# A change to a kernel

A Trainium2 kernel in raw Bass. Each change is traced through the code before it is run; then its result is given, and at the end why.

## The inputs

From the reference program:

~~~python
kernel_name = 'mk_metaformer_d1_conv_nchw256_r4_a75ec5'
_drawn_inputs = setup_inputs
def setup_inputs(seed: int=0):
    np.random.seed(seed)
    _w = jnp.asarray
    def _rec_inputs():
        import jax
        import jax.numpy as jnp
        _gk = jax.random.key(seed)
        x = 7.22e-05 + 1 * jax.random.normal(jax.random.fold_in(_gk, 1), (8, 64, 16, 16), jnp.float32)
        return x
    x = _rec_inputs()
    def _L0_conv_setup():
        import jax, jax.numpy as jnp
        import numpy as np
        key = jax.random.key(seed)
        ks = jax.random.split(key, 7)
        B, C, H, W = (8, 64, 16, 16)
        Ck, Cv, Co = (32, 32, 64)
        s = lambda fan_in: 1.0 / np.sqrt(fan_in)
        return {'x': jax.random.normal(ks[0], (B, C, H, W), dtype=jnp.float32), 'w_kq': jax.random.normal(ks[1], (Ck, C), dtype=jnp.float32) * s(C), 'b_kq': jax.random.normal(ks[2], (Ck,), dtype=jnp.float32) * s(C), 'w_v': jax.random.normal(ks[3], (Cv, C), dtype=jnp.float32) * s(C), 'b_v': jax.random.normal(ks[4], (Cv,), dtype=jnp.float32) * s(C), 'w_o': jax.random.normal(ks[5], (Co, Cv), dtype=jnp.float32) * s(Cv), 'b_o': jax.random.normal(ks[6], (Co,), dtype=jnp.float32) * s(Cv)}
    _L0_conv_all = _L0_conv_setup()
    _L0_conv_in = {k: v for k, v in _L0_conv_all.items() if k in ('w_kq', 'b_kq', 'w_v', 'b_v', 'w_o', 'b_o')}
    del _L0_conv_all
    def _L0_ffn_setup():
        import jax, jax.numpy as jnp
        import numpy as np
        N_EXPERTS = 8
        TOP_K = 2
        key = jax.random.key(seed)
        ks = jax.random.split(key, 5)
        B, T, C, E, H = (8, 512, 64, 8, 682)
        scale = 1.0 / np.sqrt(C)
        return {'x': jax.random.normal(ks[0], (B, T, C), dtype=jnp.float32), 'router_w': jax.random.normal(ks[1], (E, C), dtype=jnp.float32) * scale, 'w1': jax.random.normal(ks[2], (E, H, C), dtype=jnp.float32) * scale, 'w2': jax.random.normal(ks[3], (E, C, H), dtype=jnp.float32) * (1.0 / np.sqrt(H)), 'w3': jax.random.normal(ks[4], (E, H, C), dtype=jnp.float32) * scale}
    _L0_ffn_all = _L0_ffn_setup()
    _L0_ffn_in = {k: v for k, v in _L0_ffn_all.items() if k in ('router_w', 'w1', 'w2', 'w3')}
    del _L0_ffn_all
    return {'x': x, 'L0_conv_w_kq': _L0_conv_in['w_kq'], 'L0_conv_b_kq': _L0_conv_in['b_kq'], 'L0_conv_w_v': _L0_conv_in['w_v'], 'L0_conv_b_v': _L0_conv_in['b_v'], 'L0_conv_w_o': _L0_conv_in['w_o'], 'L0_conv_b_o': _L0_conv_in['b_o'], 'L0_ffn_router_w': _L0_ffn_in['router_w'], 'L0_ffn_w1': _L0_ffn_in['w1'], 'L0_ffn_w2': _L0_ffn_in['w2'], 'L0_ffn_w3': _L0_ffn_in['w3']}
def setup_inputs(seed=0):
    import zlib
    import numpy as np
    out = dict(_drawn_inputs(seed))
    spreads = {}
    factors = {'L0_conv_b_kq': 4.796}
    for name, (base, spread) in spreads.items():
        noise = np.random.default_rng([zlib.crc32(name.encode()), seed]).standard_normal(out[name].shape)
        drawn = base * np.exp(spread * noise) if base else spread * noise
        out[name] = jnp.asarray(drawn.astype(out[name].dtype))
    for name, factor in factors.items():
        out[name] = (out[name] * factor).astype(out[name].dtype)
    return out
~~~

## The kernel

This version passes the check below. Parts that the changes do not touch are left out, as marked.

~~~python
from contextlib import ExitStack
import concourse.bass as bass
from concourse import mybir
F32 = mybir.dt.float32
BF16 = mybir.dt.bfloat16
I32 = mybir.dt.int32
U32 = mybir.dt.uint32
ALU = mybir.AluOpType
ACT = mybir.ActivationFunctionType
AX = mybir.AxisListType
B, C, N = 8, 64, 256
CK = 32
E, H = 8, 682
K_TOP = 2
P = 128
TILES = B * N // P
BLK = 512
TPB = N // P
QUARTERS = 4
EPS = (1e-6, 1e-5)
GROUPS = ((0, 2), (2, 4), (4, 8), (8, 12), (12, 16))
GROUP_OF = (0, 1, 2, 2, 3, 3, 4, 4)
# ... lines 23 to 33 stand in the diff
OPENED = (0, 8, 16, NS)
# ... lines 35 to 53 stand in the diff
        def sb(name, shape, dt=F32):
# ... lines 55 to 61 stand in the diff
        before = sb("before", [P, P], BF16)
        ones = sb("ones", [P, P], BF16)
        carry = sb("carry", [P, B + 1, E], BF16)
        order = sb("order", [P, E])
# ... lines 66 to 68 left out
        slot_at = sb("slot_at", [P, NS])
        slot_no = sb("slot_no", [P, 1])
        zeros = sb("zeros", [P, ZW])
        y_row = sb("y_row", [P, NS], I32)
        weights = sb("weights", [P, WSLOTS, WW])
# ... lines 74 to 119 left out
        passed = sb("passed", [P, NS, E - 1])
        starts = sb("starts", [P, NS, E - 1])
        owner = sb("owner", [P, NS])
        first = sb("first", [P, NS])
        of_owner = sb("of_owner", [P, NS, E])
        starts_e = sb("starts_e", [P, NS, E])
        owned = sb("owned", [P, NS])
        row_at = sb("row_at", [P, NS])
# ... lines 128 to 140 stand in the diff
        result = sb("result", [P, B, P])
        wk, wr_in, bk = proj[:, 0:CK], proj[:, CK:CK + E], proj[0:CK, CK + E:]
        wv_x, wo_x = vo[:, 0:C + 1], vo[:, C + 1:]
        x_loaded = [sem("x_loaded_first"), sem("x_loaded_rest")]
        consts_loaded = sem("consts_loaded")
        ident_zeroed, ident_made = sem("ident_zeroed"), sem("ident_made")
        center_made, rows_set = sem("center_made"), sem("rows_set")
        products_done, products_copied = sem("products_done"), sem("products_copied")
        bias_logits_done, wu_ready = sem("bias_logits_done"), sem("wu_ready")
        ones_made, tables_made = sem("ones_made"), sem("tables_made")
        zeros_made, xs_cleared = sem("zeros_made"), sem("xs_cleared")
        dve_step = sem("dve_step")
        moments_ready, variance_ready = sem("moments_ready"), sem("variance_ready")
        rstd_ready, scale_ready = sem("rstd_ready"), sem("scale_ready")
        xn_ready = sem("xn_ready")
        xT_done, xT_ready = sem("xT_done"), sem("xT_ready")
        kq_done, kq_ready = sem("kq_done"), sem("kq_ready")
        u_done, u_ready = sem("u_done"), sem("u_ready")
        x_logits_ready = sem("x_logits_ready")
        sim_done, max_ready, probs_ready = sem("sim_done"), sem("max_ready"), sem("probs_ready")
        probsT_done, probsT_ready = sem("probsT_done"), sem("probsT_ready")
        attn_done, sum_inverted, t_ready = sem("attn_done"), sem("sum_inverted"), sem("t_ready")
        moments_t_ready, tn_ready = sem("moments_t_ready"), sem("tn_ready")
        chosen_ready, taken_ready = sem("chosen_ready"), sem("taken_ready")
        rank_done, rank_read, pos_ready = sem("rank_done"), sem("rank_read"), sem("pos_ready")
        carry_ready, counts_ready = sem("carry_ready"), sem("counts_ready")
        dispatched = [sem(f"dispatched{p}") for p in range(PHASES)]
        variance_t_ready, rstd_t_ready = sem("variance_t_ready"), sem("rstd_t_ready")
        shifted, exponents, gates_ready = sem("shifted"), sem("exponents"), sem("gates_ready")
# ... lines 170 to 176 stand in the diff
        y_copied, y_turned, y_out_ready = sem("y_copied"), sem("y_turned"), sem("y_out_ready")
        y_scattered = [sem(f"y_scattered{i}") for i in range(RING)]
        y_loaded = [sem(f"y_loaded{q}") for q in range(QUARTERS)]
        y_weighted, summed = sem("y_weighted"), sem("summed")
        result_turned, result_ready = sem("result_turned"), sem("result_ready")
# ... lines 182 to 209 stand in the diff
        def store(engine, q, h):
            engine.wait_ge(result_ready, q + 1)
            engine.dma_start(out[:, images(q), P * h:P * (h + 1)],
                             result[C * h:C * (h + 1), images(q), :]).then_inc(stored, 16)
        block = ctx.enter_context(nc.Block())
        @block.sync
        def _(sp):
            early = (slice(0, 4), slice(4, TILES))
            sp.dma_start(x_sb[:, early[0], E:], x_tok[:, early[0], :]).then_inc(x_loaded[0], 16)
            sp.dma_start(vo[0:CK, :], value_output).then_inc(consts_loaded, 16)
            sp.dma_start(vo[CK:CK + 1, C + 1:], b_o).then_inc(consts_loaded, 16)
            sp.dma_start(proj[:], projections).then_inc(consts_loaded, 16)
            sp.dma_start(x_sb[:, early[1], E:], x_tok[:, early[1], :]).then_inc(x_loaded[1], 16)
            sp.wait_ge(zeros_made, 1)
            for q in range(QUARTERS):
                part = xs[E * CAP // QUARTERS * q:E * CAP // QUARTERS * (q + 1), :]
# ... lines 226 to 264 stand in the diff
            all_scattered(sp)
            for q in range(0, QUARTERS, 2):
                load_results(sp, q)
            for q in range(QUARTERS):
                store(sp, q, 0)
            sp.wait_ge(stored, 16 * 2 * QUARTERS)
        @block.gpsimd
        def _(pool):
# ... lines 273 to 289 left out
            def scatter_row(n):
                b, at = divmod(n, TPB * K_TOP)
                if at == 0:
                    pool.wait_ge(pos_ready, b + 1)
                    pool.wait_ge(tn_ready, b + 1)
                    if b == 0:
                        pool.wait_ge(xs_cleared, 16 * QUARTERS)
                nc.gpsimd.indirect_dma_start(
# ... lines 298 to 304 stand in the diff
                nc.gpsimd.indirect_dma_start(
                    ys, bass.IndirectOffsetOnAxis(ap=y_row[:, j:j + 1], axis=0),
                    y_out[:, i % RING, h, :], None).then_inc(y_scattered[i % RING], 16)
            nc.gpsimd.memset(ident[:], 0.0).then_inc(ident_zeroed, 1)
            nc.gpsimd.memset(zeros[:], 0.0).then_inc(zeros_made, 1)
            nc.gpsimd.memset(neg_half[:], -0.5).then_inc(ident_made, 1)
            pool.wait_ge(ident_zeroed, 1)
            nc.gpsimd.affine_select(out=ident[:], in_=ident[:], compare_op=ALU.not_equal, fill=1.0, base=0,
                                    pattern=[[-1, P]], channel_multiplier=1).then_inc(ident_made, 1)
            pool.wait_ge(ident_made, 2)
# ... lines 315 to 320 stand in the diff
            inverse_deviation(2)
            pool.wait_ge(ones_made, 2)
            nc.gpsimd.affine_select(out=before[:], in_=ones[:], compare_op=ALU.is_gt, fill=0.0, base=0,
                                    pattern=[[1, P]], channel_multiplier=-1).then_inc(tables_made, 1)
            count_up(xrows[:].bitcast(I32)[:, :, :, ID], [[K_TOP, TILES], [1, K_TOP]], 0, TILES * K_TOP)
            count_up(base[:], [[CAP, E]], 0, 0)
            count_up(steps_sub[:], [[SUB, MOST]], SUB, 0)
            inverse_deviation(3)
            for p in range(PHASES):
                count_up(slot_at[:, OPENED[p]:OPENED[p + 1]], [[SUB, OPENED[p + 1] - OPENED[p]]], 0, 0)
            count_up(slot_no[:], [[1, 1]], 0, 1)
            count_up(y_row[:], [[SUB, NS]], PARK, 1)
            nc.gpsimd.affine_select(out=upto[:], in_=upto[:], compare_op=ALU.is_ge, fill=0.0, base=0,
                                    pattern=[[1, E], [-1, E]], channel_multiplier=0).then_inc(tables_made, 1)
# ... lines 335 to 359 stand in the diff
            def normalise(b):
                act.wait_ge(scale_ready, 2 * (GROUP_OF[b] + 1))
                for t in range(TPB * b, TPB * (b + 1)):
                    ins = nc.scalar.activation(xn[:, t, :], x_sb[:, t, E:], ACT.Identity,
                                               bias=shift_x[:, t:t + 1], scale=rstd[:, t:t + 1])
                ins.then_inc(xn_ready, 1)
            def xT_copy(b):
# ... lines 367 to 369 left out
                nc.scalar.copy(xT[0:C, b % 2, :], T_BANK[0:C, 0:N]).then_inc(xT_ready, 1)
# ... lines 371 to 410 left out
            for b in range(B):
# ... lines 412 to 417 left out
                if b + 2 < B:
                    exponentials(b + 2)
                if b + 3 == B:
                    nc.scalar.preload_act_table(ACT.Silu)
                if b + 4 < B:
                    normalise(b + 4)
            def columns(i):
# ... lines 425 to 456 stand in the diff
            all_scattered(act)
            for q in range(1, QUARTERS, 2):
                load_results(act, q)
# ... lines 460 to 468 left out
        def _(dve):
            steps = [0]
            def chain(ins):
                steps[0] += 1
                ins.then_inc(dve_step, 1)
                dve.wait_ge(dve_step, steps[0])
            def x_statistics(g):
                for t in range(*GROUPS[g]):
                    ins = nc.vector.bn_stats(parts[:, 0, t, :], x_sb[:, t, E:])
                chain(ins)
                for t in range(*GROUPS[g]):
                    ins = nc.vector.bn_aggr(moments[:, t, :], parts[:, 0, t, :])
                ins.then_inc(moments_ready, 1)
            def scales(g):
                part = slice(*GROUPS[g])
                dve.wait_ge(rstd_ready, g + 1)
                nc.vector.scalar_tensor_tensor(out=shift_x[:, part], in0=moments[:, part, 0], scalar=-1.0, in1=rstd[:, part],
                                               op0=ALU.mult, op1=ALU.mult).then_inc(scale_ready, 1)
                nc.vector.tensor_tensor(std[:, part], variance[:, part], rstd[:, part], ALU.mult).then_inc(scale_ready, 1)
            def x_logits(b):
                dve.wait_ge(u_ready, b + 1)
                dve.wait_ge(scale_ready, 2 * (GROUP_OF[b] + 1))
                nc.vector.tensor_tensor(x_sb[:, tiles(b), 0:E], u_sb[:, tiles(b), TX + 1:],
                                        std[:, tiles(b)].unsqueeze(2).to_broadcast([P, TPB, E]),
                                        ALU.mult).then_inc(x_logits_ready, 1)
# ... lines 494 to 497 left out
            def residual(b):
# ... lines 499 to 503 left out
                for i in range(TPB):
                    ins = nc.vector.scalar_tensor_tensor(out=rows[:, TPB * b + i, 0:TX], in0=o[:, i, 0:TX],
                                                         scalar=inv_sum[:, b, i:i + 1], in1=x_sb[:, TPB * b + i, :],
                                                         op0=ALU.mult, op1=ALU.add)
                ins.then_inc(t_ready, 1)
            def choose(b):
                dve.wait_ge(t_ready, b + 1)
                if b == 0:
                    dve.wait_ge(tables_made, TABLES)
                for t in range(TPB * b, TPB * (b + 1)):
                    ins = nc.vector.max(out=sorted8[:, t, :], in_=rows[:, t, 0:E])
                chain(ins)
                for t in range(TPB * b, TPB * (b + 1)):
                    ins = nc.vector.max_index(out=index8[:, t, :], in_max=sorted8[:, t, :], in_values=rows[:, t, 0:E])
# ... lines 518 to 526 left out
            def t_statistics(b):
                for t in range(TPB * b, TPB * (b + 1)):
                    ins = nc.vector.bn_stats(parts[:, 1, t, :], rows[:, t, E:TX])
                chain(ins)
                for t in range(TPB * b, TPB * (b + 1)):
                    ins = nc.vector.bn_aggr(moments_t[:, t, :], parts[:, 1, t, :])
                ins.then_inc(moments_t_ready, 1)
            def normalise_t(b):
# ... lines 535 to 537 left out
                for t in range(TPB * b, TPB * (b + 1)):
                    ins = nc.vector.tensor_scalar(xrows[:, t, :, 0:C], rows[:, t:t + 1, E:TX].to_broadcast([P, K_TOP, C]),
                                                  moments_t[:, t, 0:1], rstd_t[:, t:t + 1], ALU.subtract, ALU.mult)
                ins.then_inc(tn_ready, 1)
# ... lines 542 to 549 left out
            def positions(b):
                dve.wait_ge(rank_done, b + 1)
                rank = RANK_BANK[:, 0:TPB * E].rearrange("p (t e) -> p t e", e=E)
# ... lines 553 to 563 left out
            def subtiles_of_experts(p):
                dve.wait_ge(counts_ready, p + 1)
                last = p == PHASES - 1
                dims = [P, E, MOST]
                chain(nc.vector.scalar_tensor_tensor(out=over[:], in0=taken_by[:, p, :].unsqueeze(2).to_broadcast(dims),
                                                     scalar=float(SUB - 1) if last else 0.0,
                                                     in1=steps_sub[:].unsqueeze(1).to_broadcast(dims),
                                                     op0=ALU.add, op1=ALU.is_ge))
                chain(nc.vector.tensor_reduce(full[:], over[:], AX.X, ALU.add))
                if p > 0:
                    chain(nc.vector.tensor_tensor(full[:], full[:], used[:, p - 1, :], ALU.subtract))
                chain(nc.vector.tensor_tensor(upto_full[:], upto[:], full[:].unsqueeze(1).to_broadcast([P, E, E]),
                                              ALU.mult))
                chain(nc.vector.tensor_reduce(ends[:], upto_full[:], AX.X, ALU.add))
            def owners_of_slots(p):
                own = slice(OPENED[p], OPENED[p + 1])
# ... lines 580 to 590 left out
            def rows_of_slots(p):
                own = slice(OPENED[p], OPENED[p + 1])
                n = OPENED[p + 1] - OPENED[p]
                all_e = [P, n, E]
                if p == 0:
                    nc.vector.scalar_tensor_tensor(out=table[:, 1, own], in0=owner[:, own], scalar=float(CAP),
                                                   in1=row_at[:, own], op0=ALU.mult, op1=ALU.add).then_inc(table_ready, 1)
# ... lines 598 to 608 left out
            def used_up(p):
                chain(nc.vector.tensor_scalar(given[:], ends[:], float(OPENED[p + 1] - OPENED[p]), None, ALU.min))
                before_ = slice(0, E - 1)
                if p == 0:
                    chain(nc.vector.tensor_copy(used[:, p, :], given[:]))
                else:
                    chain(nc.vector.tensor_tensor(used[:, p, :], used[:, p - 1, :], given[:], ALU.add))
                chain(nc.vector.tensor_tensor(used[:, p, 1:], used[:, p, 1:], given[:, before_], ALU.subtract))
            def occupancy(p):
                own = slice(OPENED[p], OPENED[p + 1])
# ... lines 619 to 633 left out
            def weigh():
# ... lines 635 to 640 left out
                nc.vector.tensor_tensor(gates[:], expo[:, :, 0:K_TOP], share[:].unsqueeze(2).to_broadcast([P, TILES, K_TOP]),
                                        ALU.mult).then_inc(gates_ready, 1)
# ... lines 643 to 648 left out
            nc.vector.tensor_scalar(center[:], ident[0:C, 0:C], 1.0 / C, None, ALU.subtract).then_inc(center_made, 1)
# ... lines 650 to 653 left out
            nc.vector.tensor_copy(wuT[:], bank[0][0:C, 0:C + 1]).then_inc(products_copied, 1)
            nc.vector.tensor_copy(wr[:], bank[0][0:C, 2 * C:2 * C + E]).then_inc(products_copied, 1)
            nc.vector.tensor_copy(wu_x[0:C, TX + 1:], bank[0][0:C, 2 * C:2 * C + E]).then_inc(wu_ready, 1)
            nc.vector.tensor_copy(wu_x[:, E:TX], bank[0][0:C + 1, 3 * C:4 * C]).then_inc(wu_ready, 1)
            scales(0)
            dve.wait_ge(bias_logits_done, 1)
            nc.vector.tensor_copy(wu_x[:, 0:E], bank[1][0:C + 1, 0:E]).then_inc(wu_ready, 1)
# ... lines 661 to 667 left out
            row_max(1)
            x_logits(1)
            scales(3)
# ... lines 671 to 684 stand in the diff
                else:
                    dve.wait_ge(keep_ready, 1)
# ... lines 687 to 694 stand in the diff
                t_statistics(b)
                carry_on(b)
                if b + 3 < B:
                    x_logits(b + 3)
                positions(b)
                normalise_t(b)
                if b + 1 == KNOWN[0]:
# ... lines 702 to 723 stand in the diff
                if (i, s) == (0, 0):
# ... lines 725 to 752 stand in the diff
                dve.wait_ge(y_loaded[q], 16)
                nc.vector.tensor_tensor(weighted[:, quarter(q), :, :], y_in[:, quarter(q), :, :],
                                        gates[:, quarter(q), :].unsqueeze(3).to_broadcast([P, TILES // QUARTERS, K_TOP, C]),
                                        ALU.mult).then_inc(y_weighted, 1)
# ... lines 757 to 760 left out
        def _(pe):
            def transpose_x(b):
# ... lines 763 to 765 left out
                for i in range(TPB):
                    ins = nc.tensor.transpose(T_BANK[0:C, P * i:P * (i + 1)], xn[:, TPB * b + i, :], ident[:])
                ins.then_inc(xT_done, 1)
# ... lines 769 to 773 left out
            def value_out(b):
                if b >= 1:
                    pe.wait_ge(u_ready, b)
                for i in range(TPB):
                    ins = nc.tensor.matmul(U_BANK[:, UX * i:UX * (i + 1)], xT[:, b % 2, P * i:P * (i + 1)], wu_x[:],
                                           start=True, stop=True)
                ins.then_inc(u_done, 1)
            def similarity(b):
# ... lines 782 to 784 left out
                for i in range(2):
                    ins = nc.tensor.matmul(S_BANK[b % 2][:, N * i:N * (i + 1)], kq[:, b % 3, P * i:P * (i + 1)],
                                           kq[:, b % 3, :], start=True, stop=True)
                ins.then_inc(sim_done, 1)
            def transpose_probs(b):
# ... lines 790 to 792 left out
                for i in range(2):
                    for j in range(2):
                        ins = nc.tensor.transpose(PT_BANK[:, N * j + P * i:N * j + P * (i + 1)],
                                                  probs[:, b % 2, i, P * j:P * (j + 1)], ident[:])
                ins.then_inc(probsT_done, 1)
            def attend(b):
                pe.wait_ge(probsT_ready, b + 1)
                pe.wait_ge(u_ready, b + 1)
                if b >= 1:
                    pe.wait_ge(t_ready, b)
                for i in range(2):
                    for j in range(2):
                        ins = nc.tensor.matmul(O_BANK[:, (TX + 1) * i:(TX + 1) * (i + 1)],
                                               probsT[:, b % 2, j, P * i:P * (i + 1)], u_sb[:, 2 * b + j, 0:TX + 1],
                                               start=(j == 0), stop=(j == 1))
                ins.then_inc(attn_done, 1)
            def rank(b):
                if b == 0:
                    pe.wait_ge(tables_made, TABLES)
                else:
                    pe.wait_ge(rank_read, b)
                    pe.wait_ge(carry_ready, b)
                pe.wait_ge(taken_ready, b + 1)
                nc.tensor.matmul(RANK_BANK[:, 0:TPB * E], before[:], taken[:, tiles(b), :], start=True, stop=False)
                nc.tensor.matmul(RANK_BANK[:, E:TPB * E], ones[:], taken[:, TPB * b, :], start=False, stop=False)
                if b + 1 in KNOWN:
                    sums = RANK_BANK[:, TPB * E:(TPB + 1) * E]
                    for t in range(TPB * b, TPB * (b + 1)):
                        nc.tensor.matmul(sums, ones[:], taken[:, t, :], start=False, stop=False)
                    nc.tensor.matmul(sums, ones[:], carry[:, b, :], start=False, stop=False)
                nc.tensor.matmul(RANK_BANK[:, 0:TPB * E], ones[:], carry[:, b:b + 1, :].to_broadcast([P, TPB, E]),
                                 start=False, stop=True).then_inc(rank_done, 1)
# ... lines 825 to 829 left out
            nc.tensor.matmul(bank[0][0:C, 2 * C:2 * C + E], center[:], wr_in, start=True, stop=True).then_inc(products_done, 1)
# ... lines 831 to 833 left out
            nc.tensor.matmul(bank[1][0:C + 1, 0:E], wuT[:], wr[:], start=True, stop=True).then_inc(bias_logits_done, 1)
# ... lines 835 to 845 left out
            for b in range(B - 1):
# ... lines 847 to 849 left out
                if b + 2 < B:
                    similarity(b + 2)
                if b + 3 < B:
                    key_query(b + 3)
                    value_out(b + 3)
                if b + 1 < B:
# ... lines 856 to 905 stand in the diff
                if i >= 1:
# ... lines 907 to 936 stand in the diff
                    nc.tensor.matmul(bank[b // 2][C * h:C * (h + 1), at:at + P], rows[:, TPB * b + h, E:TX], ident[:],
                                     start=(b % 2 == 0), stop=False)
            for q in range(QUARTERS):
                pe.wait_ge(summed, q + 1)
                for b in range(2 * q, 2 * (q + 1)):
                    at = P * (b % 2)
                    ins = nc.tensor.matmul(bank[q][:, at:at + P], total_y[:, tiles(b), :], ident[:],
                                           start=False, stop=(b % 2 == 1))
                ins.then_inc(result_turned, 1)
def kernel(**inputs):
    import numpy as np
# ... lines 948 to 957 stand in the diff
        "x_tok": a["x"].reshape(B, C, N // P, P).transpose(3, 0, 2, 1).reshape(P, TILES, C),
        "projections": np.concatenate([a["L0_conv_w_kq"].T, a["L0_ffn_router_w"].T,
                                       np.pad(a["L0_conv_b_kq"], (0, C - CK))[:, None]], axis=1),
        "value_output": np.concatenate([a["L0_conv_w_v"], a["L0_conv_b_v"][:, None], a["L0_conv_w_o"].T], axis=1),
        "b_o": a["L0_conv_b_o"][None],
        "experts": w,
# ... lines 964 to 971 left out
    got = run_bass_kernel_spmd(nc, [arrays], core_ids=[0]).results[0]["out"]
    return got.reshape(B, C, 16, 16)
~~~

## The check

Each version is built for the chip and then run in the instruction-level simulator with its race detector on. The run must end, and the outputs must be finite and agree with the reference within bounds. A version can fail by a data race, a semaphore race, a deadlock, NaN or inf, wrong values, a read of memory that it has not written, or a refusal by the build. The simulator fills memory that was never written with NaN and refuses most reads of bytes that still belong to an earlier tile. The race detector takes semaphore waits and drains, with what follows from them, as order. Queue order serves between TensorE's matmuls and transposes, except in the row-tile case below; on another engine it does not order a compute instruction's write after an earlier compute instruction's read, whatever the distance. It also counts as data races, when nothing orders them, two engines on one PSUM bank and 32-partition quadrant, reads included; two matmuls from different row tiles of one tiling mode into one bank and quadrant; and two Pool instructions in which different Q7 cores both read or both write the same 16 partitions, the cores being counted from each operand's start partition. A wait on an engine's compute instruction covers its earlier compute instructions. Most reads of SBUF or PSUM bytes last written under another tensor's name are refused, padding included.

## Change 1, to the kernel above

~~~diff
--- before.py
+++ after.py
@@ -23,11 +23,10 @@
 TX = E + C
 UX = TX + 1 + E
 SUB = P
-HALVES = 2
-PAIR = HALVES * SUB
+QUAD = 4
 CAP = B * N
 NS = E + (K_TOP * CAP - 1) // SUB
-NT = -(-NS // HALVES)
+NQ = -(-NS // QUAD)
 MOST = CAP // SUB
 KNOWN = (4, 6, B)
 PHASES = len(KNOWN)
@@ -35,19 +34,20 @@
 assert all(OPENED[p + 1] <= -(-(K_TOP * N * KNOWN[p] - E * (SUB - 1)) // SUB) for p in range(PHASES - 1))
 RW = C + 1
 ID = C
-CHUNKS = -(-H // P)
-HP = CHUNKS * P
+FULL = H // P
+TAIL = H - FULL * P
+TAIL_AT = FULL * P
+TAIL_W = C + TAIL
+HP = TAIL_AT + TAIL_W
+CHUNKS = FULL + 1
 WW = HP + CHUNKS * C
-STEPS = CHUNKS // 2
+STEPS = CHUNKS
 PARK = K_TOP * CAP
 YROWS = PARK + NS * SUB
-WSLOTS = 8
-XRING = 8
-RING = 8
-ROWS_AT_ONCE = TPB * K_TOP * 6 + 2
-ROWS_OF_ROUND = (2, 2, 2)
-assert ROWS_AT_ONCE + sum(ROWS_OF_ROUND) == TPB * K_TOP * B
-HRING = 2 * STEPS
+WQUADS = 3
+WSLOTS = WQUADS * QUAD
+XRING = 4
+RING = 4
 ZW = E * CAP * RW // (QUARTERS * P * 8)
 def metaformer(nc, x_tok, projections, value_output, b_o, experts, xs, ys, out):
     with ExitStack() as ctx:
@@ -55,7 +55,8 @@
             return ctx.enter_context(nc.sbuf_tensor(name, shape, dt))
         def sem(name):
             return ctx.enter_context(nc.semaphore(name))
-        bank = [ctx.enter_context(nc.psum_tensor(f"bank{i}", [P, BLK], F32)) for i in range(8)]
+        psum = ctx.enter_context(nc.psum_tensor("psum", [P, 8, BLK], F32))
+        bank = [psum[:, i, :] for i in range(8)]
         ident = sb("ident", [P, P])
         neg_half = sb("neg_half", [P, TILES])
         center = sb("center", [C, C])
@@ -128,13 +129,12 @@
         limit = sb("limit", [P, NS])
         table = sb("table", [P, 2, NS], I32)
         keep = sb("keep", [P, NS], I32)
-        x_in = sb("x_in", [P, XRING, HALVES, RW])
-        x_pairs = sb("x_pairs", [P, 2, HALVES, 2, C])
-        x_cols = sb("x_cols", [P, 2, PAIR])
+        x_in = sb("x_in", [P, XRING, QUAD, RW])
+        x_cols = sb("x_cols", [P, 2, QUAD * SUB])
         act_sb = sb("act_sb", [P, 3, BLK])
-        hid = sb("hid", [P, HRING, BLK])
-        y_cols = sb("y_cols", [P, 2, P])
-        y_out = sb("y_out", [P, RING, HALVES, C])
+        hid = sb("hid", [P, 2, STEPS, BLK])
+        y_cols = sb("y_cols", [P, 2, 2 * P])
+        y_out = sb("y_out", [P, RING, QUAD, C])
         y_in = sb("y_in", [P, TILES, K_TOP, C])
         weighted = sb("weighted", [P, TILES, K_TOP, C])
         total_y = sb("total_y", [P, TILES, C])
@@ -170,7 +170,7 @@
         keep_ready, table_ready = sem("keep_ready"), sem("table_ready")
         w_loaded = [sem(f"w_loaded{i}") for i in range(WSLOTS)]
         x_in_loaded = [sem(f"x_in_loaded{i}") for i in range(XRING)]
-        x_paired, y_row_ready = sem("x_paired"), sem("y_row_ready")
+        hid_cleared, y_row_ready = sem("hid_cleared"), sem("y_row_ready")
         x_turned, x_cols_ready = sem("x_turned"), sem("x_cols_ready")
         h1_done, h3_done = sem("h1_done"), sem("h3_done")
         silu_done, hid_done, hid_used = sem("silu_done"), sem("hid_done"), sem("hid_used")
@@ -182,28 +182,31 @@
         stored = sem("stored")
         S_BANK, PT_BANK, O_BANK = bank[0:2], bank[2], bank[3]
         T_BANK, K_BANK, U_BANK, RANK_BANK = bank[4], bank[5], bank[6], bank[7]
-        H1_BANK, H3_BANK, Y_BANK, X_BANK, R_BANK = bank[0:2], bank[2:5], bank[5], bank[6], bank[7]
+        H1_BANK, H3_BANK, Y_BANK, X_BANK, R_BANK = bank[0:2], (bank[4], bank[3], bank[2]), bank[5], bank[6], bank[7]
+        TAIL_BANKS = psum[:, 1:3, 0:2 * SUB]
         TABLES = 9 + PHASES
         CONST_DMAS = 3
-        PER_TILE = 16 * HALVES
-        def halves(i):
-            return range(min(HALVES, NS - HALVES * i))
+        def members(i):
+            return range(min(QUAD, NS - QUAD * i))
+        def landed_in(i):
+            return 16 * sum(len(members(k)) for k in range(i % XRING, i + 1, XRING))
         def live(i, columns):
-            n = len(halves(i))
-            return columns.rearrange("p (c q) -> p c q", q=PAIR)[:, :, 0:n * SUB]
+            return columns[:, 0:SUB * len(members(i))]
+        def tail_at(h):
+            return 2 * SUB * (h % 2) + SUB * (h // 2)
         def tiles(b):
             return slice(TPB * b, TPB * (b + 1))
         def phase_of(b):
             return next(p for p in range(PHASES) if b < KNOWN[p])
-        def pairs_of(p):
-            return range(-(-OPENED[p] // HALVES), -(-OPENED[p + 1] // HALVES))
+        def quads_of(p):
+            return range(-(-OPENED[p] // QUAD), -(-OPENED[p + 1] // QUAD))
         def quarter(q):
             return slice(TILES // QUARTERS * q, TILES // QUARTERS * (q + 1))
         def images(q):
             return slice(B // QUARTERS * q, B // QUARTERS * (q + 1))
         def all_scattered(engine):
             for r in range(RING):
-                engine.wait_ge(y_scattered[r], 16 * sum(len(halves(i)) for i in range(r, NT, RING)))
+                engine.wait_ge(y_scattered[r], 16 * sum(len(members(i)) for i in range(r, NQ, RING)))
         def load_results(engine, q):
             by_token = ys[0:PARK, :].rearrange("(p t k) c -> p t k c", t=TILES, k=K_TOP)
             engine.dma_start(y_in[:, quarter(q), :, :], by_token[:, quarter(q), :, :]).then_inc(y_loaded[q], 16)
@@ -226,39 +229,39 @@
                 sp.dma_start(part.rearrange("(p r) c -> p (r c)", p=P).rearrange("p (r z) -> p r z", z=ZW),
                              zeros[:].unsqueeze(1).to_broadcast([P, 8, ZW])).then_inc(xs_cleared, 16)
             def load_weights(i, owners):
-                if i >= WSLOTS // HALVES:
-                    sp.wait_ge(hid_used, STEPS * (i - WSLOTS // HALVES + 1))
-                for h in halves(i):
-                    s = (HALVES * i + h) % WSLOTS
-                    sp.dma_start(weights[:, s, :], experts[bass.ds(owners[h], 1)].rearrange("o p c -> p (o c)")
-                                 ).then_inc(w_loaded[s], 16)
+                if i >= WQUADS:
+                    sp.wait_ge(hid_used, i - WQUADS + 1)
+                for h in members(i):
+                    slot = (QUAD * i + h) % WSLOTS
+                    sp.dma_start(weights[:, slot, :], experts[bass.ds(owners[h], 1)].rearrange("o p c -> p (o c)")
+                                 ).then_inc(w_loaded[slot], 16)
             def owners_of(i):
-                return [sp.value_load(table[0:1, 0, HALVES * i + h:HALVES * i + h + 1], min_val=0, max_val=E - 1)
-                        for h in halves(i)]
+                return [sp.value_load(table[0:1, 0, QUAD * i + h:QUAD * i + h + 1], min_val=0, max_val=E - 1)
+                        for h in members(i)]
             def rows_of(i):
-                return [sp.value_load(table[0:1, 1, HALVES * i + h:HALVES * i + h + 1], min_val=0, max_val=E * CAP - SUB)
-                        for h in halves(i)]
+                return [sp.value_load(table[0:1, 1, QUAD * i + h:QUAD * i + h + 1], min_val=0, max_val=E * CAP - SUB)
+                        for h in members(i)]
             def load_rows(i, at):
                 if i >= XRING:
                     sp.wait_ge(y_row_ready, i - XRING + 1)
-                    sp.wait_ge(x_paired, i - XRING + 1)
-                for h in halves(i):
+                    sp.wait_ge(x_turned, i - XRING + 1)
+                for h in members(i):
                     sp.dma_start(x_in[:, i % XRING, h, :], xs[bass.ds(at[h], SUB), :]).then_inc(x_in_loaded[i % XRING], 16)
             def landed(p):
                 sp.wait_ge(dispatched[p], 16 * TPB * K_TOP * (KNOWN[p] - (KNOWN[p - 1] if p else 0)))
             sp.wait_ge(table_ready, 1)
             load_weights(0, owners_of(0))
-            early_rows = [rows_of(i) for i in range(2)]
+            early_rows = [rows_of(0)]
             landed(0)
-            for i in pairs_of(0):
-                load_rows(i, early_rows[i] if i < 2 else rows_of(i))
+            for i in quads_of(0):
+                load_rows(i, early_rows[i] if i < 1 else rows_of(i))
                 if i > 0:
                     load_weights(i, owners_of(i))
             for p in range(1, PHASES):
                 sp.wait_ge(table_ready, p + 1)
-                for i in pairs_of(p):
+                for i in quads_of(p):
                     at = rows_of(i)
-                    if i == pairs_of(p)[0]:
+                    if i == quads_of(p)[0]:
                         landed(p)
                     load_rows(i, at)
                     load_weights(i, owners_of(i))
@@ -298,7 +301,7 @@
                     xs, bass.IndirectOffsetOnAxis(ap=pos[:, b, at:at + 1], axis=0),
                     xrows[:, TPB * b + at // K_TOP, at % K_TOP, :], None).then_inc(dispatched[phase_of(b)], 16)
             def scatter_result(j):
-                i, h = divmod(j, HALVES)
+                i, h = divmod(j, QUAD)
                 if h == 0:
                     pool.wait_ge(y_out_ready, i + 1)
                     pool.wait_ge(y_row_ready, i + 1)
@@ -315,6 +318,7 @@
             inverse_deviation(0)
             inverse_deviation(1)
             nc.gpsimd.memset(ones[:], 1.0).then_inc(ones_made, 1)
+            nc.gpsimd.memset(hid[:, :, FULL, :], 0.0).then_inc(hid_cleared, 1)
             nc.gpsimd.memset(upto[:], 1.0).then_inc(ones_made, 1)
             count_up(order[:], [[1, E]], 0, 0)
             count_up(carry[:, 0, :], [[CAP // P, E]], 0, 0)
@@ -335,25 +339,13 @@
             inverse_deviation(4)
             pool.wait_ge(tables_made, TABLES)
             t_deviation(0)
-            rows_done, results_done = 0, 0
             for b in range(B):
-                own = range(TPB * K_TOP * b, min(TPB * K_TOP * (b + 1), ROWS_AT_ONCE))
+                own = range(TPB * K_TOP * b, TPB * K_TOP * (b + 1))
                 for n in own:
                     if n == own[-1] and b + 1 < B:
                         t_deviation(b + 1)
                     scatter_row(n)
-                    rows_done += 1
-            for i in range(NT):
-                pool.wait_ge(h1_done, STEPS * i + 1)
-                paced = i < len(ROWS_OF_ROUND)
-                for n in range(ROWS_OF_ROUND[i] if paced else 0):
-                    scatter_row(rows_done)
-                    rows_done += 1
-                for n in range(0 if paced else HALVES + i % 2):
-                    if results_done < HALVES * (i - 1):
-                        scatter_result(results_done)
-                        results_done += 1
-            for j in range(results_done, NS):
+            for j in range(NS):
                 scatter_result(j)
         @block.scalar
         def _(act):
@@ -425,32 +417,39 @@
                 act.wait_ge(x_turned, i + 1)
                 if i >= 2:
                     act.wait_ge(h3_done, STEPS * (i - 1))
-                n = SUB * len(halves(i))
-                nc.scalar.copy(x_cols[:, i % 2, 0:n], X_BANK[:, 0:n]).then_inc(x_cols_ready, 1)
+                nc.scalar.copy(live(i, x_cols[:, i % 2, :]), live(i, X_BANK)).then_inc(x_cols_ready, 1)
             def silu(g):
+                i, s = divmod(g, STEPS)
                 act.wait_ge(h1_done, g + 1)
                 if g >= 3:
                     act.wait_ge(hid_done, g - 2)
-                i = g // STEPS
-                nc.scalar.activation(live(i, act_sb[:, g % 3, :]), live(i, H1_BANK[g % 2][:]), ACT.Silu
-                                     ).then_inc(silu_done, 1)
+                if s < FULL:
+                    nc.scalar.activation(live(i, act_sb[:, g % 3, :]), live(i, H1_BANK[g % 2]), ACT.Silu
+                                         ).then_inc(silu_done, 1)
+                else:
+                    act.wait_ge(h3_done, g + 1)
+                    nc.scalar.activation(act_sb[0:TAIL, g % 3, :].rearrange("p (k n) -> p k n", k=2),
+                                         TAIL_BANKS[C:C + TAIL], ACT.Silu).then_inc(silu_done, 1)
             def y_copy(i):
-                act.wait_ge(hid_used, STEPS * (i + 1))
+                act.wait_ge(hid_used, i + 1)
                 if i >= 2:
                     act.wait_ge(y_turned, i - 1)
-                n = C * len(halves(i))
-                nc.scalar.copy(y_cols[0:n, i % 2, :], Y_BANK[0:n, 0:P]).then_inc(y_copied, 1)
+                n = len(members(i))
+                whole, odd = P * (n // 2), C * (n % 2)
+                ins = nc.scalar.copy(y_cols[:, i % 2, 0:whole], Y_BANK[:, 0:whole])
+                if odd:
+                    ins = nc.scalar.copy(y_cols[0:odd, i % 2, whole:whole + P], Y_BANK[0:odd, whole:whole + P])
+                ins.then_inc(y_copied, 1)
             columns(0)
-            for i in range(NT):
-                if i >= 2:
-                    y_copy(i - 2)
+            for i in range(NQ):
+                if i >= 1:
+                    y_copy(i - 1)
                 silu(STEPS * i)
-                silu(STEPS * i + 1)
-                if i + 1 < NT:
+                if i + 1 < NQ:
                     columns(i + 1)
-                silu(STEPS * i + 2)
-            y_copy(NT - 2)
-            y_copy(NT - 1)
+                for s in range(1, STEPS):
+                    silu(STEPS * i + s)
+            y_copy(NQ - 1)
             nc.scalar.preload_act_table(ACT.Exp)
             act.wait_ge(shifted, 1)
             nc.scalar.activation(expo[:], shift[:], ACT.Exp).then_inc(exponents, 1)
@@ -671,14 +670,10 @@
             x_statistics(4)
             x_logits(2)
             scales(4)
-            def pair_up(i):
-                slot, n = i % XRING, len(halves(i))
-                dve.wait_ge(x_in_loaded[slot], PER_TILE * (i // XRING) + 16 * n)
-                if i >= 2:
-                    dve.wait_ge(x_turned, i - 1)
-                nc.vector.tensor_copy(x_pairs[:, i % 2, 0:n, :, :], x_in[:, slot, 0:n, 0:C].unsqueeze(2)
-                                      .to_broadcast([P, n, 2, C])).then_inc(x_paired, 1)
-                own = slice(HALVES * i, HALVES * i + n)
+            def rows_in(i):
+                slot, n = i % XRING, len(members(i))
+                dve.wait_ge(x_in_loaded[slot], landed_in(i))
+                own = slice(QUAD * i, QUAD * i + n)
                 ids = x_in[:, slot, 0:n, ID].bitcast(I32)
                 if own.stop <= OPENED[PHASES - 1]:
                     nc.vector.tensor_copy(y_row[:, own], ids).then_inc(y_row_ready, 1)
@@ -687,8 +682,6 @@
                     nc.vector.copy_predicated(y_row[:, own], keep[:, own], ids).then_inc(y_row_ready, 1)
             for b in range(B):
                 residual(b)
-                if b == B - 2:
-                    pair_up(0)
                 choose(b)
                 if b + 2 < B:
                     row_max(b + 2)
@@ -702,22 +695,26 @@
                     subtiles_of_experts(0)
                     owners_of_slots(0)
                     rows_of_slots(0)
-            pair_up(1)
             used_up(0)
             subtiles_of_experts(1)
             def multiply(g):
+                i, s = divmod(g, STEPS)
                 dve.wait_ge(silu_done, g + 1)
                 dve.wait_ge(h3_done, g + 1)
-                if g >= HRING:
-                    dve.wait_ge(hid_used, g - HRING + 1)
-                i = g // STEPS
-                nc.vector.tensor_tensor(live(i, hid[:, g % HRING, :]), live(i, H3_BANK[g % 3][:]),
-                                        live(i, act_sb[:, g % 3, :]), ALU.mult).then_inc(hid_done, 1)
+                if i >= 2:
+                    dve.wait_ge(hid_used, i - 1)
+                if s < FULL:
+                    nc.vector.tensor_tensor(live(i, hid[:, i % 2, s, :]), live(i, H3_BANK[g % 3]),
+                                            live(i, act_sb[:, g % 3, :]), ALU.mult).then_inc(hid_done, 1)
+                else:
+                    nc.vector.tensor_tensor(hid[0:TAIL, i % 2, s, :].rearrange("p (k n) -> p k n", k=2), TAIL_BANKS[0:TAIL],
+                                            act_sb[0:TAIL, g % 3, :].rearrange("p (k n) -> p k n", k=2),
+                                            ALU.mult).then_inc(hid_done, 1)
             def results(i):
                 dve.wait_ge(y_turned, i + 1)
                 if i >= RING:
-                    dve.wait_ge(y_scattered[i % RING], PER_TILE * (i // RING))
-                n = len(halves(i))
+                    dve.wait_ge(y_scattered[i % RING], 16 * sum(len(members(k)) for k in range(i % RING, i, RING)))
+                n = len(members(i))
                 nc.vector.tensor_copy(y_out[:, i % RING, 0:n, :], R_BANK[:, 0:C * n].rearrange("p (h c) -> p h c", c=C)
                                       ).then_inc(y_out_ready, 1)
             def tables_between(i, s):
@@ -725,28 +722,28 @@
                     owners_of_slots(1)
                 elif (i, s) == (0, 1):
                     rows_of_slots(1)
+                elif (i, s) == (0, 4):
+                    used_up(1)
+                elif (i, s) == (0, 5):
+                    subtiles_of_experts(2)
                 elif (i, s) == (1, 1):
-                    used_up(1)
-                elif (i, s) == (1, 2):
-                    subtiles_of_experts(2)
-                elif (i, s) == (2, 1):
                     owners_of_slots(2)
-                elif (i, s) == (3, 1):
+                elif (i, s) == (1, 3):
                     rows_of_slots(2)
-                elif (i, s) == (4, 1):
+                elif (i, s) == (1, 5):
                     occupancy(2)
-                elif (i, s) == (7, 1):
+                elif (i, s) == (3, 4):
                     gate_shifts()
-            for i in range(NT):
+            rows_in(0)
+            for i in range(NQ):
                 for s in range(STEPS):
                     multiply(STEPS * i + s)
-                    if s == 0 and i + 2 < NT:
-                        pair_up(i + 2)
+                    if s == 0 and i >= 1:
+                        results(i - 1)
                     tables_between(i, s)
-                if i >= 2:
-                    results(i - 2)
-            results(NT - 2)
-            results(NT - 1)
+                if i + 1 < NQ:
+                    rows_in(i + 1)
+            results(NQ - 1)
             weigh()
             dve.wait_ge(gates_ready, 1)
             for q in range(QUARTERS):
@@ -856,50 +853,58 @@
                     transpose_probs(b + 1)
                 rank(b)
             def turn_x(i):
-                pe.wait_ge(x_paired, i + 1)
+                pe.wait_ge(x_in_loaded[i % XRING], landed_in(i))
                 if i == 0:
                     pe.wait_ge(u_ready, B)
                 else:
                     pe.wait_ge(x_cols_ready, i)
-                for h in halves(i):
-                    ins = nc.tensor.transpose(X_BANK[:, P * h:P * (h + 1)], x_pairs[:, i % 2, h, :, :], ident[:])
+                for h in members(i):
+                    ins = nc.tensor.transpose(X_BANK[:, P * h:P * (h + 1)],
+                                              x_in[:, i % XRING, h, 0:C].unsqueeze(1).to_broadcast([P, 2, C]), ident[:])
                 ins.then_inc(x_turned, 1)
             def up(g):
                 i, s = divmod(g, STEPS)
                 if s == 0:
                     pe.wait_ge(x_cols_ready, i + 1)
-                    for h in halves(i):
-                        j = HALVES * i + h
+                    for h in members(i):
+                        j = QUAD * i + h
                         pe.wait_ge(w_loaded[j % WSLOTS], 16 * (j // WSLOTS + 1))
                 if g >= 2:
                     pe.wait_ge(silu_done, g - 1)
                 if g >= 3:
                     pe.wait_ge(hid_done, g - 2)
-                for half in range(2):
-                    at = P * (2 * s + half)
-                    for h in halves(i):
-                        slot = (HALVES * i + h) % WSLOTS
-                        dst = slice(PAIR * half + SUB * h, PAIR * half + SUB * (h + 1))
-                        src = slice(SUB * h, SUB * (h + 1))
-                        first_ = nc.tensor.matmul(H1_BANK[g % 2][:, dst], weights[0:C, slot, at:at + P],
+                for h in members(i):
+                    slot = (QUAD * i + h) % WSLOTS
+                    src = slice(SUB * h, SUB * (h + 1))
+                    if s < FULL:
+                        first_ = nc.tensor.matmul(H1_BANK[g % 2][:, src], weights[0:C, slot, P * s:P * (s + 1)],
                                                   x_cols[0:C, i % 2, src], start=True, stop=True)
-                        second_ = nc.tensor.matmul(H3_BANK[g % 3][:, dst], weights[C:P, slot, at:at + P],
+                        second_ = nc.tensor.matmul(H3_BANK[g % 3][:, src], weights[C:P, slot, P * s:P * (s + 1)],
                                                    x_cols[C:P, i % 2, src], start=True, stop=True)
+                    else:
+                        rows_ = slice(C * (h % 2), C * (h % 2 + 1))
+                        ins = nc.tensor.matmul(TAIL_BANKS[0:TAIL_W, h % 2, SUB * (h // 2):SUB * (h // 2 + 1)],
+                                               weights[rows_, slot, TAIL_AT:TAIL_AT + TAIL_W], x_cols[rows_, i % 2, src],
+                                               start=True, stop=True)
+                        if h % 2 == 0:
+                            first_ = ins
+                        else:
+                            second_ = ins
                 first_.then_inc(h1_done, 1)
                 second_.then_inc(h3_done, 1)
-            def down(g):
-                i, s = divmod(g, STEPS)
-                pe.wait_ge(hid_done, g + 1)
-                if s == 0 and i >= 1:
+            def down(i):
+                if i >= 1:
                     pe.wait_ge(y_copied, i)
-                for half in range(2):
-                    chunk = 2 * s + half
-                    at = HP + C * chunk
-                    for h in halves(i):
-                        slot = (HALVES * i + h) % WSLOTS
-                        src = slice(PAIR * half + SUB * h, PAIR * half + SUB * (h + 1))
-                        ins = nc.tensor.matmul(Y_BANK[C * h:C * (h + 1), 0:P], weights[:, slot, at:at + C],
-                                               hid[:, g % HRING, src], start=(chunk == 0), stop=(chunk == CHUNKS - 1))
+                else:
+                    pe.wait_ge(hid_cleared, 1)
+                for s in range(STEPS):
+                    pe.wait_ge(hid_done, STEPS * i + s + 1)
+                    for h in members(i):
+                        slot = (QUAD * i + h) % WSLOTS
+                        at = SUB * h if s < FULL else tail_at(h)
+                        ins = nc.tensor.matmul(Y_BANK[C * (h % 2):C * (h % 2 + 1), P * (h // 2):P * (h // 2 + 1)],
+                                               weights[:, slot, HP + C * s:HP + C * (s + 1)], hid[:, i % 2, s, at:at + SUB],
+                                               start=(s == 0 and h < 2), stop=(s == STEPS - 1), skip_group_check=True)
                 ins.then_inc(hid_used, 1)
             def turn_y(i):
                 pe.wait_ge(y_copied, i + 1)
@@ -907,30 +912,27 @@
                     pe.wait_ge(y_out_ready, i)
                 else:
                     pe.wait_ge(rank_read, B)
-                n = C * len(halves(i))
-                nc.tensor.transpose(R_BANK[:, 0:n], y_cols[0:n, i % 2, :], ident[0:n, 0:n]).then_inc(y_turned, 1)
+                n = len(members(i))
+                for k in range(-(-n // 2)):
+                    m = C * min(2, n - 2 * k)
+                    ins = nc.tensor.transpose(R_BANK[:, P * k:P * k + m], y_cols[0:m, i % 2, P * k:P * (k + 1)], ident[0:m, 0:m])
+                ins.then_inc(y_turned, 1)
             turn_x(0)
             attend(B - 1)
-            for i in range(NT + 2):
-                if i < NT:
-                    up(STEPS * i)
-                    if i == 0:
-                        rank(B - 1)
-                        pe.wait_ge(t_ready, B)
-                    up(STEPS * i + 1)
-                if i + 1 < NT:
+            for i in range(NQ):
+                up(STEPS * i)
+                if i == 0:
+                    rank(B - 1)
+                    pe.wait_ge(t_ready, B)
+                if i + 1 < NQ:
                     turn_x(i + 1)
-                if 2 <= i < NT:
-                    turn_y(i - 2)
-                if i < NT:
-                    up(STEPS * i + 2)
-                if 1 <= i <= NT:
-                    for s in range(STEPS):
-                        down(STEPS * (i - 1) + s)
-                if i >= NT:
-                    turn_y(i - 2)
-            pe.wait_ge(silu_done, STEPS * NT)
-            pe.wait_ge(hid_done, STEPS * NT)
+                if i >= 1:
+                    turn_y(i - 1)
+                for s in range(1, STEPS):
+                    up(STEPS * i + s)
+                down(i)
+            turn_y(NQ - 1)
+            pe.wait_ge(hid_done, STEPS * NQ)
             for b in range(B):
                 at = P * (b % 2)
                 for h in range(TPB):
@@ -948,10 +950,14 @@
     import concourse.bacc as bacc
     from concourse.bass_utils import run_bass_kernel_spmd
     a = {k: np.asarray(v) for k, v in inputs.items()}
-    w = np.zeros((E, P, WW), a["L0_ffn_w1"].dtype)
-    w[:, 0:C, 0:H] = a["L0_ffn_w1"].transpose(0, 2, 1)
-    w[:, C:P, 0:H] = a["L0_ffn_w3"].transpose(0, 2, 1)
-    w2 = np.zeros((E, HP, C), a["L0_ffn_w2"].dtype)
+    w1, w3 = a["L0_ffn_w1"].transpose(0, 2, 1), a["L0_ffn_w3"].transpose(0, 2, 1)
+    w = np.zeros((E, P, WW), w1.dtype)
+    w[:, 0:C, 0:TAIL_AT] = w1[:, :, 0:TAIL_AT]
+    w[:, C:P, 0:TAIL_AT] = w3[:, :, 0:TAIL_AT]
+    for half in (slice(0, C), slice(C, P)):
+        w[:, half, TAIL_AT:TAIL_AT + TAIL] = w3[:, :, TAIL_AT:]
+        w[:, half, TAIL_AT + C:HP] = w1[:, :, TAIL_AT:]
+    w2 = np.zeros((E, CHUNKS * P, C), a["L0_ffn_w2"].dtype)
     w2[:, 0:H] = a["L0_ffn_w2"].transpose(0, 2, 1)
     w[:, :, HP:] = w2.reshape(E, CHUNKS, P, C).transpose(0, 2, 1, 3).reshape(E, P, CHUNKS * C)
     arrays = {
~~~

### Trace

1. Hunks in order.
 - Constants: pairs become quads. NS=39, NQ=10 (last quad 3 members), FULL=5, TAIL=42, TAIL_AT=640, TAIL_W=106, HP=746, WW=1130, STEPS=6. Rings: 12 weight slots, x_in 4, y_out 4.
 - PSUM: one tensor `psum` of [P, 8, BLK], with `bank[i]` as its slices.
 - Buffers: `x_pairs` goes; `x_cols`, `hid`, `y_cols` grow. `hid_cleared` replaces `x_paired`.
 - Helpers: H3 banks become (4, 3, 2); `TAIL_BANKS` is banks 1 and 2, columns 0:256.
 - SP: quad loads with new ring waits.
 - Pool: a memset of `hid[:, :, FULL, :]`; all row scatters, then all result scatters.
 - ACT: `columns`, `silu`, `y_copy` and their order.
 - DVE: `rows_in`, `multiply`, `results`, and a new table schedule.
 - PE: `turn_x` reads x_in broadcast, `up` has a tail branch, `down` runs per quad, `turn_y` makes two transposes.
 - Host: new packing of the experts.

2. Space. Weights go from 8·1152·4=36864 to 12·1130·4=54240 bytes and hid from 12288 to 24576. x_cols gains 2048, y_cols gains 1024, x_pairs gives back 2048. Growth is 30688 bytes per partition. The printed and inferable buffers sum well below the roughly 208 KiB usable, though some declarations are left out. PSUM is exactly 8·2 KiB.

3. Do the tail columns match the host data? Both 64-row halves of `w` hold w3 at 640:682, zeros to 704, and w1 at 704:746. Even h uses partitions 0:64, odd h 64:128; both halves of x_cols hold x, because each transpose takes x twice. The output has h3 on partitions 0:42 and h1 on 64:106. `silu` reads `TAIL_BANKS[C:C+TAIL]`, which is h1, into act_sb[0:42]; `multiply` reads partitions 0:42, which is h3. They agree.

4. Is the hidden tail read where it was written? DVE writes columns 256·(h%2)+128·(h//2), which is what `tail_at` gives. w2 chunk 5 has real rows 0:42 and zeros below, and hid partitions 42:128 must be finite: Pool's memset makes them zero and PE waits `hid_cleared`. DVE has no direct wait on it before `multiply(5)`, a possible write-write race. However, the memset precedes every `tables_made` increment after it on Pool, and `choose(0)` waits for TABLES. The last such increments come after the memset, so that wait covers it.

5. Row tiles. A normal step sends row tile 0 to H1 and row tile 64 to H3. The tail has g=6i+5, so g%2=1 and g%3=2: banks 1 and 2. Even h (row tile 0) goes to bank 1, odd h (row tile 64) to bank 2. Banks 1 and 2 thus see the same row tiles in the tail as in normal steps. The PSUM page's warning about different row tiles in one bank is respected.

6. Who may still be in banks 1 and 2 at up(5)? `silu_done >= 4` covers silu(3) on bank 1, and `hid_done >= 3` covers multiply(2) on bank 2. ACT's tail silu waits h1_done and h3_done, so both banks are complete, and DVE then waits silu_done. Concurrent multiplies 3 and 4 are in banks 4 and 3.

7. After the tail, up(7) overwrites bank 1 with `hid_done >= 5` only, while multiply(5) reads bank 1 too. Is that open? The PE queue has `down(0)` before up(6), and it waits `hid_done` 6. The same holds for down(i) before up(6i+7). No overlap is left.

8. First use of the permuted banks. up(0) writes bank 4, formerly T_BANK; its readers made xT, which key_query and value_out consumed before u_ready 8, waited in `turn_x(0)`. The xT wait inside `key_query` is left out. Bank 0 and bank 1 probabilities were already transposed by then.

9. Accumulation in Y_BANK. At s=0, h=0 starts partitions 0:64 and h=1 starts 64:128. Each clears the bits over the whole bank in its quadrants, so h=2 and h=3 with start False overwrite columns 128:256, and later s adds. h=2 is issued after h=0 and h=3 after h=1, so nothing is cleared late. `skip_group_check=True` drops only the group check.

10. `turn_x` operand: x_in[...,0:C] as [P,2,C] with step 0, free dims only; partition dim is untouched and TensorE reads SBUF. X_BANK takes 4·128 columns, one full bank. Reuse of x_in at i=4 waits y_row_ready 1 and x_turned 1, both readers. landed_in(9)=16·(4+4+3)=176, matching quads 1, 5, 9.

11. Weights: load_weights(3) waits hid_used 1, which is down(0), owner of slots 0..3. Slot count for j=36: 16·4, its loads being j=0,12,24,36. hid[i%2] at i=2 waits hid_used 1. x_cols at i=2 waits h3_done 6; on a full quad that increment is on h=3, last.

12. Last quad, n=3. Tail: `first_` is h=2 and `second_` h=1, so h3_done comes earlier than h1_done, but silu waits both. ACT and DVE read bank 2 columns 128:256, unwritten by this tail; up(56) wrote bank 2 columns 0:384 under the same name, finite, and `hid` for h=3 is never consumed. y_copy takes [0:128] whole, then 64 partitions of 128:256. turn_y makes m=128 then m=64, and results reads 192 columns, all written.

13. Deadlock, i=0: PE does up(0), rank(7), t_ready wait, turn_x(1), up(1..5), down(0). DVE's positions(7) needs rank(7), available before any multiply. ACT does silu(0), columns(1), silu(1..5), so up(6)'s x_cols_ready 2 arrives.
 Middle, i=4: ACT y_copy(3) needs down(3), passed; PE turn_y(3) needs it; DVE results(3) after multiply(24) needs turn_y(3), issued before up(25). results(4) waits y_scattered[0] 64, and Pool needs only y_out_ready 1 and y_row_ready 1 once the row scatters are out.
 Last: y_copy(9), turn_y(9), results(9) close in order.

14. Tables: turn_x(2), in i=1, needs table_ready 2, from (0,1). turn_x(4), in i=3, needs table_ready 3, from (1,3). rows_in(4), at the end of i=3, needs keep_ready, from (1,5). SP's landed(2) needs the row scatters of images 6 and 7, which Pool issues with no wait of its own on the expert loop; image 7's need rank(7), which PE issues after up(0). Relative table order is kept; visible intermediates are chained, and some table bodies are left out.

15. Result ring and end: y_cols waits y_turned i-1; R_BANK waits y_out_ready i. Totals in all_scattered use members over step RING. The residual transposes into banks 0..3 wait hid_done 60, which includes every silu through multiply's own wait.

16. Weighing: no fault found. The riskiest new access is DVE's tail read of bank 1, which outlives silu and is not covered by `up`'s own waits; `pe.wait_ge(hid_done, STEPS * i + s + 1)` in `down` closes it. Residual doubt lies in the builder's acceptance of the eight-bank tensor and the broadcast transpose operand. The forecast is a pass.

Verdict before the run: it passes the check (chance of passing: 83 in 100).

### Result

The version was refused by the build.

~~~text
AssertionError: matmul: the stationary operand (lhsT) lowers to [[1040, 128], [0, 2], [1, 64]], which must be a [K, M] pattern with exactly one free dimension (got 3 dims including the partition dim); slice or rearrange lhsT so its free dims merge (the compiler back end: "RHS AP can only have one free dimension")
  line 977, in kernel: metaformer(nc, *args, xs, ys, out.rearrange("b c n -> c b n"))
  line 757, in metaformer: @block.tensor
  line 920, in _: turn_x(0)
  line 862, in turn_x: ins = nc.tensor.transpose(X_BANK[:, P * h:P * (h + 1)],
~~~

## Trying a fix

The message is about `turn_x(0)`. The transpose takes `x_in[:, i % XRING, h, 0:C].unsqueeze(1).to_broadcast([P, 2, C])` as its stationary operand. `[1040, 128]` is the partition dim, a row being 4·4·65 = 1040 elements; `[0, 2]` is the broadcast and `[1, 64]` the columns. A step of 0 cannot merge with the run of 64, so two free dims remain where one is allowed. The change dropped `x_pairs`, which held the doubled columns, and put the broadcast there. Step 16 only doubted it. The repair must still put x on partitions 0:64 and 64:128 of `X_BANK`. Two products with `ident`, one per output half, do that from the plain [128, 64] slice and need no `x_pairs`. The other printed stationary operands have one free dim; `carry`'s broadcast is a moving operand.

~~~diff
--- before.py
+++ after.py
@@ -860,6 +860,7 @@
                     pe.wait_ge(x_cols_ready, i)
                 for h in members(i):
-                    ins = nc.tensor.transpose(X_BANK[:, P * h:P * (h + 1)],
-                                              x_in[:, i % XRING, h, 0:C].unsqueeze(1).to_broadcast([P, 2, C]), ident[:])
+                    for half in range(2):
+                        ins = nc.tensor.matmul(X_BANK[C * half:C * (half + 1), P * h:P * (h + 1)],
+                                               x_in[:, i % XRING, h, 0:C], ident[:], start=True, stop=True)
                 ins.then_inc(x_turned, 1)
             def up(g):
~~~

Each stationary operand becomes 128 partitions by 64 contiguous columns, the same form as the final residual products, which also write both partition halves. Both products contract 128 rows, so no row tile differs, and each half owns its quadrants and each member its columns. `x_turned` still rises once per quad, on the last product, and space is unchanged. Multiplying by `ident` needs finite rows, which cleared `xs` supplies. The remaining risk is a later refusal or race in code of the change that was never reached. Chance of passing: 82 in 100.

The patched version passed the check.

The run confirms that the plain [128, 64] slice is accepted as the stationary operand and that the two products per member fill `X_BANK` correctly for the check; the patched version was not run on a chip. The patch cures the fault for the check, adds no wait and keeps the direct read of `x_in`. It gives up the single transpose per member. The same form stands at no other printed place.

## Why change 1 failed

The rule that decides the case comes from the build's message: a stationary operand has one free dimension after merging. The TensorE page of the Trainium skill gives a transpose as `out = in.T @ identity`, which makes the data that operand. Before the change, VectorE's copy in `pair_up` took the broadcast as its input and laid the doubled row down as one run.

On a chip. The build refuses this version, so no program exists and nothing reaches a chip.

The trace in hindsight. Step 10 is where the fault was missed; its facts are true but do not make the operand legal: "`x_in[...,0:C]` as [P,2,C] with step 0, free dims only; partition dim is untouched and TensorE reads SBUF." It checked memory and partitions and took any free pattern to suit any TensorE operand. It neither named the operand as stationary nor asked whether its dimensions merge.

The printed unsqueeze and broadcast were enough to decide that. Step 1 recorded the removal of `x_pairs` without asking why a copy had been needed. Step 16 named the "broadcast transpose operand" as residual doubt but left it untested and ranked a read of bank 1 as the riskiest access.

The halves of `x_cols` in step 3 and the accumulation rule in step 9 hold. The patched version passed with the tail banks and the accumulation unchanged, and it needed no staging copy, since the doubling can be done on the output partitions.

To carry over. When a change feeds a new view to a transpose or matmul, as when it removes a staging copy, write the stationary operand as step and count pairs and check that its free dimensions merge into one; a step of 0 beside a step of 1 does not when both counts are above 1.
